# A change to a kernel

A Trainium2 kernel in raw Bass. Each change is traced through the code before it is run; then its result is given, and at the end why.

## The inputs

From the reference program:

~~~python
kernel_name = 'mk_xattn_ffn_d1_seqx_r8_2e0500'
~~~

The reference program's inputs, by name, type and shape:

~~~text
x: float32 [16, 128, 128]
ctx_1024: float32 [16, 77, 128]
L0_xattn_wq: float32 [128, 128]
L0_xattn_bq: float32 [128]
L0_xattn_wk: float32 [128, 128]
L0_xattn_bk: float32 [128]
L0_xattn_wv: float32 [128, 128]
L0_xattn_bv: float32 [128]
L0_xattn_wo: float32 [128, 128]
L0_xattn_bo: float32 [128]
L0_ffn_Wg: float32 [4, 128, 4]
L0_ffn_bg: float32 [4, 4]
L0_ffn_W1: float32 [4, 128, 512]
L0_ffn_b1: float32 [4, 512]
L0_ffn_W2: float32 [4, 512, 128]
L0_ffn_b2: float32 [4, 128]
~~~

## The kernel

This version passes the check below. Parts that the changes do not touch are left out, as marked.

~~~python
from contextlib import ExitStack
import concourse.bass as bass
# ... lines 3 to 8 stand in the diff
P = 128
EPS = 1e-5
def xattn_moe(nc, x, ctx_t, w_qkv, w_o, b_qk, b_v, b_o, wg, bg, w1, b1, w2, b2, out):
    NB, S, D = x.shape
    KEYS = ctx_t.shape[1] // NB
    KPAD = KEYS + KEYS % 2
    H, DH = 16, 8
    G, J = 4, 4
    QUAD = 4
    QT, QK = QUAD * S, QUAD * KEYS
    NQ = NB // QUAD
    HH = H // 2
    E, R = b2.shape[1], wg.shape[1] // b2.shape[1]
    FC = b1.shape[1] // E
    T = NB * S // 2
    TG = T // P
    STEPS = E * FC
    RS = 2 * STEPS
    HALF = 512
# ... lines 28 to 33 stand in the diff
        def sem(name):
            return stack.enter_context(nc.semaphore(name))
        ident = sb("ident", [P, P])
        wqkv = sb("wqkv", [P, 3, D])
        wqkv_hi = sb("wqkv_hi", [P, 3, D], F32R)
        wqkv_lo = sb("wqkv_lo", [P, 3, D], F32R)
        wo = sb("wo", [P, D])
        bqk = sb("bqk", [P, 2])
        bv = sb("bv", [KEYS, D])
        bo = sb("bo", [P, D])
        head_mask = sb("head_mask", [P, J])
        wgs = sb("wgs", [P, R * E])
        bgs = sb("bgs", [P, R * E])
        w1_hi = sb("w1_hi", [P, STEPS * P], F32R)
        w1_lo = sb("w1_lo", [P, STEPS * P], F32R)
        w2_hi = sb("w2_hi", [P, STEPS * P], F32R)
# ... lines 50 to 115 stand in the diff
        s_y, s_stt, s_acc, s_chi, s_split = sem("s_y"), sem("s_stt"), sem("s_acc"), sem("s_chi"), sem("s_split")
        s_tanh2 = sem("s_tanh2")
        s_gl, s_gate, s_arg, s_tanh, s_cw = sem("s_gl"), sem("s_gate"), sem("s_arg"), sem("s_tanh"), sem("s_cw")
        s_cwp, s_cwt, s_row, s_cwb = sem("s_cwp"), sem("s_cwt"), sem("s_row"), sem("s_cwb")
        s_ftp, s_fin, s_out = sem("s_ftp"), sem("s_fin"), sem("s_out")
        logit = sb("logit", [P, TG, E])
        hi2 = sb("hi2", [P, TG, 2])
        lo2 = sb("lo2", [P, TG, 2])
# ... lines 124 to 130 left out
        tanh = sb("tanh", [P, TG, E])
        cw = sb("cw", [P, P])
        cw_t = sb("cw_t", [E * TG, P])
        ps_h = ps[:, 0:4].rearrange("p (s b) c -> p s (b c)", s=2)
        ps_y = ps[:, 4:6]
        block = stack.enter_context(nc.Block())
        def wait_apart(eng, semaphore, value):
            eng.wait_ge(semaphore, value)
# ... lines 139 to 145 stand in the diff
            sp.dma_start(w1s.rearrange("p (e f) -> p e f", e=E), w1.rearrange("e h f -> h e f")).then_inc(s_in_f, 16)
            for dst, src in ((wgs[:], wg), (bgs[:], bg[None, :].to_broadcast([P, R * E])), (b1s[:], b1), (b2s[:], b2)):
                sp.dma_start(dst, src).then_inc(s_in_f, 16)
            sp.dma_start(w2s.rearrange("p (c h) -> p c h", h=D), w2.rearrange("(c p) h -> p c h", p=P)).then_inc(s_in_w2, 16)
            def row(n):
                sp.wait_ge(s_cwt, n + 1)
                sp.dma_start(cw_row, cw_t[:]).then_inc(s_row, 16)
            row(0)
            with sp.Fori(0, R - 1) as r:
# ... lines 155 to 157 left out
            for t in range(2):
                for i in range(2):
                    n = 2 * t + i
                    sp.wait_ge(s_fin, n + 1)
                    sp.dma_start(out.rearrange("b s d -> s b d")[:, 4 * n:4 * n + 4],
                                 xb[:, 4 * n:4 * n + 4]).then_inc(s_out, 16)
            sp.wait_ge(s_out, 64)
        @block.gpsimd
        def _(pool):
            nc.gpsimd.memset(ident[:], 0.0).then_inc(s_pool, 1)
            nc.gpsimd.memset(later[:], 0.0).then_inc(s_pool, 1)
# ... lines 169 to 175 stand in the diff
            nc.gpsimd.memset(cw[:], 0.0).then_inc(s_pool, 1)
            for e in range(E):
# ... lines 178 to 195 stand in the diff
                    nc.gpsimd.tensor_tensor(k_slot[:, slot, part], k[:, one].bitcast(F32).to_broadcast([P, J, KPAD]),
                                            head_mask[:, :, None].to_broadcast([P, J, KPAD]), ALU.mult).then_inc(s_qk_slot, 1)
# ... lines 198 to 224 stand in the diff
            def spread(t, n):
                wait_apart(pool, s_row, 16 * (n + 1))
                nc.gpsimd.partition_broadcast(cw_all[:, t].rearrange("p e t -> p (e t)"), cw_row, P)\
                    .then_inc(s_cwb, 1)
            def accumulate(r, k):
                t, y = k // STEPS, 8 * r + k // FC
                pool.wait_ge(s_stt, 2 * y + 4)
                pool.wait_ge(s_acc, y + 2)
                nc.gpsimd.tensor_tensor(cur[:, t], cur[:, t], y_w[:, (k // FC) % 2], ALU.add).then_inc(s_acc, 1)
            def split(r, t):
                n = 2 * r + t
                wait_apart(pool, s_acc, 8 * r + 4 * t + 6)
                nc.gpsimd.tensor_copy(cur_hi[:, t], cur[:, t]).then_inc(s_chi, 1)
                pool.wait_ge(s_chi, n + 1)
                nc.gpsimd.tensor_tensor(cur_lo[:, t], cur[:, t], cur_hi[:, t].bitcast(F32), ALU.subtract)\
# ... lines 240 to 244 left out
                    if k == 31 and not last:
                        spread(0, 2 * r + 2)
                    accumulate(r, k)
                    if k % STEPS == STEPS - 1 and not last:
                        split(r, k // STEPS)
            spread(0, 0)
            with pool.Fori(0, R - 1) as r:
                round_(r, False)
# ... lines 253 to 276 stand in the diff
                    if not (last and n == 3):
# ... lines 278 to 292 stand in the diff
                    act.wait_ge(s_lo, m - 1)
                nc.scalar.activation(hid[:, c % 2], ps_h[:, c % 2], ACT.Gelu_apprx_tanh,
                                     bias=b1s[:, c:c + 1]).then_inc(s_gelu, 1)
                act.wait_ge(s_gelu, m + 1)
                nc.scalar.activation(hid_hi[:, c % RING], hid[:, c % 2], ACT.Copy).then_inc(s_hi, 1)
            def gate_tanh(n):
                act.wait_ge(s_arg, n + 1)
                nc.scalar.activation(tanh[:], arg[:], ACT.Tanh, scale=0.5).then_inc(s_tanh, 1)
# ... lines 301 to 306 left out
                    if k + LAG < RS or not last:
                        hidden(RS * r + k + LAG, (k + LAG) % STEPS)
            gate_tanh(0)
            for m in range(LAG):
                hidden(m, m)
            with act.Fori(0, R - 1) as r:
                round_(r, False)
            round_(R - 1, True)
        @block.vector
        def _(dve):
            dve.wait_ge(s_in_w, 96)
# ... lines 318 to 363 stand in the diff
                nc.vector.tensor_reduce(top[:, half].rearrange("p (g j) -> p g j", j=J), score, AX_X, ALU.max).then_inc(s_top, 1)
                dve.wait_ge(s_top, u + 1)
                nc.vector.tensor_tensor(probs[:, half].rearrange("p (g j) k -> p g j k", j=J), score,
                                        top[:, half].rearrange("p (g j) -> p g j", j=J)[:, :, :, None].to_broadcast([P, 2, J, KEYS]),
# ... lines 368 to 403 stand in the diff
                ins.then_inc(s_gate, 1)
                dve.wait_ge(s_gate, GATE * n + i + 1)
            def gate_logits(n, r):
                dve.wait_ge(s_gl, n + 1)
                step(n, 0, nc.vector.tensor_tensor(
                    logit[:], ps[:, 6, 0:TG * E].rearrange("p (g e) -> p g e", e=E),
                    bgs[:, bass.ds(r * E, E)][:, None, :].to_broadcast([P, TG, E]), ALU.add))
# ... lines 411 to 417 left out
            def gate_args(n):
                step(n, 7, nc.vector.tensor_tensor(arg1[:], logit[:], v12[:, 0, :, None].to_broadcast([P, TG, E]), ALU.subtract))
                step(n, 8, nc.vector.tensor_tensor(arg[:], logit[:], v12[:, 3, :, None].to_broadcast([P, TG, E]), ALU.subtract))
                nc.vector.tensor_tensor(arg[:], arg[:], arg1[:], ALU.add).then_inc(s_arg, 1)
            def gate_beats(n):
                step(n, 9, nc.vector.tensor_tensor(
                    ge[:], logit[:, :, :, None].to_broadcast([P, TG, E, E]),
                    logit[:, :, None, :].to_broadcast([P, TG, E, E]), ALU.is_ge))
                step(n, 10, nc.vector.tensor_tensor(ge[:], ge[:], later[:], ALU.mult))
                step(n, 11, nc.vector.tensor_tensor(beat[:], ge[:], ge[:].rearrange("p g e j -> p g j e"), ALU.subtract))
            def gate_wins(n):
                step(n, 12, nc.vector.tensor_tensor(wins2[:], beat[:, :, :, 0:2], beat[:, :, :, 2:4], ALU.add))
                step(n, 13, nc.vector.tensor_tensor(wins[:], wins2[:, :, :, 0], wins2[:, :, :, 1], ALU.add))
                step(n, 14, nc.vector.tensor_tensor(wins[:], wins[:], wins_needed[:], ALU.is_ge))
            def gate_weights(n):
                dve.wait_ge(s_tanh, n + 1)
                nc.vector.tensor_scalar(tanh[:], tanh[:], 0.5, 0.5, ALU.mult, ALU.add).then_inc(s_tanh2, 1)
                dve.wait_ge(s_tanh2, n + 1)
                nc.vector.tensor_tensor(cw[:, 0:E * TG].rearrange("p (e g) -> p g e", e=E), tanh[:], wins[:],
                                        ALU.mult).then_inc(s_cw, 1)
            def gate_turned(n):
                dve.wait_ge(s_cwp, n + 1)
                nc.vector.tensor_copy(cw_t[:], ps[0:E * TG, 7, 0:P]).then_inc(s_cwt, 1)
            def hidden_low(m, c):
                dve.wait_ge(s_hi, m + 1)
                nc.vector.tensor_tensor(hid_lo[:, c % RING], hid[:, c % 2], hid_hi[:, c % RING].bitcast(F32),
                                        ALU.subtract).then_inc(s_lo, 1)
            def weigh(r, k):
# ... lines 446 to 449 left out
                for h in range(2):
                    nc.vector.scalar_tensor_tensor(
                        y_w[:, (k // FC) % 2, h * HALF:(h + 1) * HALF], ps_y[:, h], b2s[:, e:e + 1],
                        cw_all[:, t, e, h * HALF:(h + 1) * HALF], ALU.add, ALU.mult).then_inc(s_stt, 1)
            def finish(n):
                dve.wait_ge(s_ftp, n + 1)
                nc.vector.tensor_tensor(xb[:, 4 * n:4 * n + 4], ps[:, 6 + n % 2].rearrange("p (b d) -> p b d", d=D),
                                        x1[:, 4 * n:4 * n + 4], ALU.add).then_inc(s_fin, 1)
# ... lines 458 to 492 left out
            with dve.Fori(0, R - 1) as r:
                round_(r, False)
            round_(R - 1, True)
            finish(2)
            finish(3)
        @block.tensor
        def _(pe):
            def product(dst, w_hi, w_lo, a_hi, a_lo, start=True, stop=True):
                nc.tensor.matmul(dst, w_hi, a_lo, start=start, stop=False)
                nc.tensor.matmul(dst, w_lo, a_hi, start=False, stop=False)
# ... lines 503 to 522 stand in the diff
                if not (isinstance(u, int) and u < 2):
                    pe.wait_ge(s_sub, u - 1)
                for step, (qp, kp) in enumerate(((0, 1), (1, 0), (0, 0))):
                    for g in (2 * half, 2 * half + 1):
                        rows = slice(32 * g, 32 * g + 32)
                        last = nc.tensor.matmul(ps_score[:, g, 0:J * KPAD], q_slot[rows, slot, qp],
                                                k_slot[rows, slot, kp].rearrange("p j k -> p (j k)"),
                                                start=(step == 0), stop=(step == 2))
                last.then_inc(s_score, 1)
            def turn_probs(u, half):
                pe.wait_ge(s_exp, u + 1)
                if not (isinstance(u, int) and u < 1):
                    pe.wait_ge(s_pt, u)
                for i in range(HH):
                    last = nc.tensor.transpose(ps_pt[:, i], probs[:, half, i], ident[:])
                last.then_inc(s_ptp, 1)
            def values(u, b, half, slot):
                pe.wait_ge(s_pt, u + 1)
                if half == 0:
                    pe.wait_ge(s_v_slot, b + 1)
                    if not (isinstance(b, int) and b < 2):
# ... lines 544 to 559 stand in the diff
            pair(0, False)
            with pe.Fori(1, NB // 2 - 1) as p:
# ... lines 562 to 581 stand in the diff
                    last = nc.tensor.matmul(ps[:, 6, i * E:(i + 1) * E], cur[:, t, i * P:(i + 1) * P],
                                            wgs[:, bass.ds(r * E, E)], start=True, stop=True)
                last.then_inc(s_gl, 1)
            def turn_gate(n):
                pe.wait_ge(s_cw, n + 1)
                nc.tensor.transpose(ps[:, 7, 0:P], cw[:], ident[:]).then_inc(s_cwp, 1)
            def first(m, c, t, n, wait_slot=True):
# ... lines 589 to 592 left out
                w = slice(c * P, (c + 1) * P)
                for h in range(2):
                    cols = slice(h * HALF, (h + 1) * HALF)
                    last = product(ps_h[:, c % 2, cols], w1_hi[:, w], w1_lo[:, w], cur_hi[:, t, cols], cur_lo[:, t, cols])
                last.then_inc(s_w1, 1)
            def second(r, k):
                c, y = k % STEPS, 8 * r + k // FC
                pe.wait_ge(s_lo, RS * r + k + 1)
                w = slice(c * P, (c + 1) * P)
                for h in range(2):
                    if c % FC == 0:
                        pe.wait_ge(s_stt, 2 * y + h + 1)
                    cols = slice(h * HALF, (h + 1) * HALF)
                    last = product(ps_y[:, h], w2_hi[:, w], w2_lo[:, w], hid_hi[:, c % RING, cols],
                                   hid_lo[:, c % RING, cols], c % FC == 0, c % FC == FC - 1)
                if c % FC == FC - 1:
                    last.then_inc(s_y, 1)
            def turn_back(n):
                t = n // 2
                pe.wait_ge(s_acc, 8 * (R - 1) + 4 * t + 6)
                for i in range(4):
                    c = (n % 2) * 4 + i
                    last = nc.tensor.transpose(ps[:, 6 + n % 2, i * P:(i + 1) * P], cur[:, t, c * P:(c + 1) * P], ident[:])
                last.then_inc(s_ftp, 1)
            def round_(r, last):
                for k in range(RS):
# ... lines 619 to 631 left out
                    if a < RS:
                        first(RS * r + a, a % STEPS, a // STEPS, 2 * r + a // STEPS)
                    elif not last:
                        first(RS * r + a, a % STEPS, 0, 2 * r + 2)
            pe.wait_ge(s_fsplit, 2)
            gate(0, 0, 0)
            for m in range(LAG):
                first(m, m, 0, 0, wait_slot=(m >= 2))
            turn_gate(0)
            with pe.Fori(0, R - 1) as r:
# ... lines 642 to 645 left out
def kernel(x, ctx_1024, L0_xattn_wq, L0_xattn_bq, L0_xattn_wk, L0_xattn_bk, L0_xattn_wv, L0_xattn_bv, L0_xattn_wo,
# ... lines 647 to 652 left out
    D = x.shape[-1]
    ctx = np.asarray(ctx_1024)
    arrays = {
        "x": laid(x),
        "ctx_t": laid(ctx.reshape(-1, D).T),
        "w_qkv": laid(np.stack([np.asarray(w).T for w in (L0_xattn_wq, L0_xattn_wk, L0_xattn_wv)], axis=1)),
        "w_o": laid(np.asarray(L0_xattn_wo).T),
# ... lines 660 to 662 left out
        "wg": laid(np.asarray(L0_ffn_Wg).transpose(1, 0, 2).reshape(D, -1)),
        "bg": laid(np.asarray(L0_ffn_bg).reshape(-1)),
        "w1": laid(L0_ffn_W1),
        "b1": laid(np.asarray(L0_ffn_b1).reshape(-1, 128).T),
        "w2": laid(np.asarray(L0_ffn_W2).reshape(-1, D)),
        "b2": laid(np.asarray(L0_ffn_b2).T),
# ... lines 669 to 676 left out
~~~

## The check

Each version is built for the chip and then run in the instruction-level simulator with its race detector on. The run must end, and the outputs must be finite and agree with the reference within bounds. A version can fail by a data race, a semaphore race, a deadlock, NaN or inf, wrong values, a read of memory that it has not written, or a refusal by the build. The simulator fills memory that was never written with NaN and refuses most reads of bytes that still belong to an earlier tile.

## Change 1, to the kernel above

~~~diff
--- before.py
+++ after.py
@@ -3,6 +3,8 @@
 from concourse import mybir
 F32 = mybir.dt.float32
 F32R = mybir.dt.float32r
+BF16 = mybir.dt.bfloat16
+F16 = mybir.dt.float16
 ALU = mybir.AluOpType
 ACT = mybir.ActivationFunctionType
 AX_X = mybir.AxisListType.X
@@ -28,6 +30,8 @@
     LAG = 3
     RING = 4
     SCALE = float(DH) ** -0.5
+    PSCALE = 2.0 ** 14
+    POOL_CONSTANTS = 15
     with ExitStack() as stack:
         def sb(name, shape, dt=F32):
             return stack.enter_context(nc.sbuf_tensor(name, shape, dt))
@@ -50,66 +54,73 @@
         w2_lo = sb("w2_lo", [P, STEPS * P], F32R)
         b1s = sb("b1s", [P, STEPS])
         b2s = sb("b2s", [P, E])
-        minus_half = sb("minus_half", [P, QUAD])
+        minus_half = sb("minus_half", [P, NB])
         later = sb("later", [P, TG, E, E])
         wins_needed = sb("wins_needed", [P, TG, E])
         xb = sb("xb", [P, NB, D])
         ctx_all = sb("ctx_all", [P, NB * KEYS])
-        stats = sb("stats", [P, QUAD, 6])
-        mean_var = sb("mean_var", [P, QUAD, 2])
-        var_eps = sb("var_eps", [P, QUAD])
-        rstd = sb("rstd", [P, QUAD])
-        xn = sb("xn", [P, QUAD, D])
-        ctx_hi = sb("ctx_hi", [P, QK], F32R)
-        ctx_lo = sb("ctx_lo", [P, QK], F32R)
-        k_full = sb("k_full", [P, QK])
+        stats = sb("stats", [P, NB, 6])
+        mean_var = sb("mean_var", [P, NB, 2])
+        var_eps = sb("var_eps", [P, NB])
+        rstd = sb("rstd", [P, NB])
+        xn = sb("xn", [P, 2, QUAD, D])
+        attn_t = ctx_all[:, 0:2 * QT].rearrange("p (s c) -> p s c", s=2)
         q_slot = sb("q_slot", [P, 2, 2, S], F32R)
         k_slot = sb("k_slot", [P, 2, 2, J, KPAD], F32R)
-        v_slot = sb("v_slot", [KEYS, 2, H, DH + 1])
+        v_slot = sb("v_slot", [KEYS, 2, H * 3 * (DH + 1)], BF16)
         top = sb("top", [P, 2, HH])
+        summed = sb("summed", [P, H, DH + 1])
         sum_inv = sb("sum_inv", [P, H])
-        attn_t = sb("attn_t", [P, QT])
         x1 = sb("x1", [P, NB, D])
         cur = sb("cur", [P, 2, T])
-        cur_hi = sb("cur_hi", [P, 2, T], F32R)
-        cur_lo = sb("cur_lo", [P, 2, T], F32R)
-        hid = sb("hid", [P, 2, T])
         def parts_of(whole, *sizes):
             at = [sum(sizes[:i]) for i in range(len(sizes) + 1)]
             assert at[-1] <= whole.shape[1]
             return [whole[:, a:b] for a, b in zip(at, at[1:])]
         shared_r = sb("shared_r", [P, 2 * RING * T], F32R)
-        q_hi, q_lo, k_hi, k_lo, xt_hi, xt_lo = parts_of(shared_r, NB * S, NB * S, NB * KPAD, NB * KPAD, QT, QT)
+        q_hi, q_lo, k_hi, k_lo = parts_of(shared_r, NB * S, NB * S, NB * KPAD, NB * KPAD)
         q_hi, q_lo, k_hi, k_lo = (a.rearrange("p (b s) -> p b s", b=NB) for a in (q_hi, q_lo, k_hi, k_lo))
         hid_hi, hid_lo = (a.rearrange("p (s t) -> p s t", s=RING) for a in parts_of(shared_r, RING * T, RING * T))
         shared = sb("shared", [P, 2 * E * T])
-        v_one, probs, probs_t, attn, q_full = parts_of(shared, NB * H * (DH + 1), H * KEYS, 2 * HH * S, NB * D, QT)
-        v_one = v_one[0:KEYS].rearrange("p (b h d) -> p b h d", b=NB, h=H)
+        v_parts, probs, probs_t, v_full = parts_of(shared, NB * H * 3 * (DH + 1) // 2, H * KEYS, 2 * HH * S, 2 * QT)
+        v_parts = v_parts[0:KEYS].bitcast(BF16).rearrange("p (b h c d) -> p b h c d", b=NB, h=H, c=3)
         probs = probs.rearrange("p (s h k) -> p s h k", s=2, h=HH)
-        probs_t = probs_t[0:KEYS].rearrange("p (s h t) -> p s h t", s=2, h=HH)
-        attn = attn.rearrange("p (b d) -> p b d", b=NB)
+        probs_t = probs_t[0:KEYS].bitcast(F16).rearrange("p (s c h t) -> p s c h t", s=2, c=2, h=HH)
+        v_full = v_full[0:KEYS].rearrange("p (s c) -> p s c", s=2)
+        attn = cur[:].rearrange("p t (b d) -> p (t b) d", d=D)
         cw_all = shared[:].rearrange("p (t e c) -> p t e c", t=2, e=E)
         w12s = sb("w12s", [P, 2 * STEPS * P])
         w1s, w2s = parts_of(w12s, STEPS * P, STEPS * P)
         cw_row = w12s[0:1, 0:E * T]
+        hid_or = sb("hid_or", [P, 2 * T])
+        hid = hid_or[:].rearrange("p (s t) -> p s t", s=2)
+        q_full, k_full = parts_of(hid_or, 2 * QT, 2 * QK)
+        q_full, k_full = q_full.rearrange("p (s c) -> p s c", s=2), k_full.rearrange("p (s c) -> p s c", s=2)
+        curs_r = sb("curs_r", [P, 4 * T], F32R)
+        cur_hi, cur_lo = (a.rearrange("p (t c) -> p t c", t=2) for a in parts_of(curs_r, 2 * T, 2 * T))
+        xt_hi, xt_lo = (a.rearrange("p (s c) -> p s c", s=2) for a in parts_of(curs_r, 2 * QT, 2 * QT))
+        ctx_r = sb("ctx_r", [P, 2 * NB * KEYS], F32R)
+        ctx_hi, ctx_lo = parts_of(ctx_r, NB * KEYS, NB * KEYS)
         x_or_y = sb("x_or_y", [P, NB * D])
         x_all = x_or_y[:].rearrange("p (b d) -> p b d", b=NB)
         y_w = x_or_y[:].rearrange("p (s t) -> p s t", s=2)
         ps = stack.enter_context(nc.psum_tensor("ps", [P, 8, 512], F32))
         ps_score = ps[:, 0:4]
         ps_pt = ps[0:KEYS, 4:6].rearrange("p b (h s) -> p (b h) s", s=S)
-        ps_o = ps[:, 6:8, 0:H * (DH + 1)].rearrange("p b (h d) -> p b h d", d=DH + 1)
-        s_in_x, s_in_w, s_in_f, s_in_w2 = sem("s_in_x"), sem("s_in_w"), sem("s_in_f"), sem("s_in_w2")
+        ps_o = ps[:, 6:8, 0:H * 3 * (DH + 1)].rearrange("p b (h c d) -> p b h c d", c=3, d=DH + 1)
+        s_in_x = [sem(f"s_in_x{q}") for q in range(NQ)]
+        s_in_w, s_in_f, s_in_w2 = sem("s_in_w"), sem("s_in_f"), sem("s_in_w2")
         s_ident, s_pool, s_mask, s_wsplit, s_fsplit = sem("s_ident"), sem("s_pool"), sem("s_mask"), sem("s_wsplit"), sem("s_fsplit")
-        s_whi, s_unread = sem("s_whi"), sem("s_unread")
+        s_whi, s_unread, s_xb = sem("s_whi"), sem("s_unread"), sem("s_xb")
         s_stats, s_mv, s_ve, s_rstd, s_xn = sem("s_stats"), sem("s_mv"), sem("s_ve"), sem("s_rstd"), sem("s_xn")
         s_xtp, s_xth, s_xtl = sem("s_xtp"), sem("s_xth"), sem("s_xtl")
         s_qp, s_qf, s_ql = sem("s_qp"), sem("s_qf"), sem("s_ql")
         s_ctxh, s_ctx, s_kp, s_kf, s_kl = sem("s_ctxh"), sem("s_ctx"), sem("s_kp"), sem("s_kf"), sem("s_kl")
-        s_vp, s_v = sem("s_vp"), sem("s_v")
+        s_vp, s_vf, s_vsplit, s_v = sem("s_vp"), sem("s_vf"), sem("s_vsplit"), sem("s_v")
         s_qk_slot, s_v_slot = sem("s_qk_slot"), sem("s_v_slot")
         s_score, s_top, s_sub, s_exp = sem("s_score"), sem("s_top"), sem("s_sub"), sem("s_exp")
-        s_ptp, s_pt, s_pv, s_inv, s_attn = sem("s_ptp"), sem("s_pt"), sem("s_pv"), sem("s_inv"), sem("s_attn")
+        s_ptp, s_pth, s_pt, s_osum = sem("s_ptp"), sem("s_pth"), sem("s_pt"), sem("s_osum")
+        s_pv, s_inv, s_attn = sem("s_pv"), sem("s_inv"), sem("s_attn")
         s_atp, s_at, s_op, s_x1 = sem("s_atp"), sem("s_at"), sem("s_op"), sem("s_x1")
         s_ctp, s_ct, s_chi3, s_cur3 = sem("s_ctp"), sem("s_ct"), sem("s_chi3"), sem("s_cur3")
         s_w1, s_gelu, s_hi, s_lo = sem("s_w1"), sem("s_gelu"), sem("s_hi"), sem("s_lo")
@@ -139,7 +150,9 @@
             eng.sem_inc(s_unread, 1)
         @block.sync
         def _(sp):
-            sp.dma_start(x_all, x.rearrange("b s d -> s b d")).then_inc(s_in_x, 16)
+            for q in range(NQ):
+                quad = slice(q * QUAD, (q + 1) * QUAD)
+                sp.dma_start(x_all[:, quad], x.rearrange("b s d -> s b d")[:, quad]).then_inc(s_in_x[q], 16)
             for dst, src in ((wqkv[:], w_qkv), (ctx_all[:], ctx_t), (wo[:], w_o), (bqk[:], b_qk),
                              (bv[:], b_v[None, :].to_broadcast([KEYS, D])), (bo[:], b_o[None, :].to_broadcast([P, D]))):
                 sp.dma_start(dst, src).then_inc(s_in_w, 16)
@@ -169,7 +182,8 @@
             pool.wait_ge(s_pool, 2)
             nc.gpsimd.affine_select(out=ident[:], in_=ident[:], compare_op=ALU.not_equal, fill=1.0, base=0,
                                     pattern=[[-1, P]], channel_multiplier=1).then_inc(s_ident, 1)
-            nc.gpsimd.memset(v_one, 1.0).then_inc(s_pool, 1)
+            nc.gpsimd.memset(v_parts[:, :, :, 0, DH], 1.0).then_inc(s_pool, 1)
+            nc.gpsimd.memset(v_parts[:, :, :, 1:3, DH], 0.0).then_inc(s_pool, 1)
             nc.gpsimd.memset(k_hi.bitcast(F32), 0.0).then_inc(s_pool, 1)
             nc.gpsimd.memset(k_lo.bitcast(F32), 0.0).then_inc(s_pool, 1)
             nc.gpsimd.memset(minus_half[:], -0.5).then_inc(s_pool, 1)
@@ -178,18 +192,29 @@
                 nc.gpsimd.memset(wins_needed[:, :, e], 2.0 - e).then_inc(s_pool, 1)
                 if e < E - 1:
                     nc.gpsimd.memset(later[:, :, e, e + 1:E], 1.0).then_inc(s_pool, 1)
-            def inverse_deviation(n):
-                wait_apart(pool, s_mv, n + 1)
-                nc.gpsimd.tensor_scalar(var_eps[:], mean_var[:, :, 1], EPS, 1.0, ALU.add, ALU.mult).then_inc(s_ve, 1)
+            def inverse_deviation(n, q):
+                quad = slice(q * QUAD, (q + 1) * QUAD)
+                pool.wait_ge(s_mv, n + 1)
+                nc.gpsimd.tensor_scalar(var_eps[:, quad], mean_var[:, quad, 1], EPS, 1.0, ALU.add, ALU.mult).then_inc(s_ve, 1)
                 pool.wait_ge(s_ve, n + 1)
-                nc.gpsimd.tensor_tensor(rstd[:], var_eps[:], minus_half[:], ALU.pow).then_inc(s_rstd, 1)
+                nc.gpsimd.tensor_tensor(rstd[:, quad], var_eps[:, quad], minus_half[:, quad], ALU.pow).then_inc(s_rstd, 1)
             pool.wait_ge(s_in_w, 96)
-            with pool.Fori(0, NQ) as q:
-                inverse_deviation(q)
-                nc.gpsimd.tensor_copy(ctx_hi[:], ctx_all[:, bass.ds(q * QK, QK)]).then_inc(s_ctxh, 1)
-                wait_apart(pool, s_ctxh, q + 1)
-                nc.gpsimd.tensor_tensor(ctx_lo[:], ctx_all[:, bass.ds(q * QK, QK)], ctx_hi[:].bitcast(F32),
-                                        ALU.subtract).then_inc(s_ctx, 1)
+            nc.gpsimd.tensor_copy(ctx_hi, ctx_all[:]).then_inc(s_ctxh, 1)
+            inverse_deviation(0, 0)
+            pool.wait_ge(s_ctxh, 1)
+            nc.gpsimd.tensor_tensor(ctx_lo, ctx_all[:], ctx_hi.bitcast(F32), ALU.subtract).then_inc(s_ctx, 1)
+            for q in range(1, NQ):
+                inverse_deviation(q, q)
+            for q in range(NQ):
+                pool.wait_ge(s_vf, q + 1)
+                full = v_full[:, q % 2].rearrange("p (b h d) -> p b h d", b=QUAD, h=H)
+                parts = [v_parts[:, q * QUAD:(q + 1) * QUAD, :, c, 0:DH] for c in range(3)]
+                for c in range(2):
+                    nc.gpsimd.tensor_copy(parts[c], full).then_inc(s_vsplit, 1)
+                    pool.wait_ge(s_vsplit, 4 * q + 2 * c + 1)
+                    nc.gpsimd.tensor_tensor(full, full, parts[c], ALU.subtract).then_inc(s_vsplit, 1)
+                    pool.wait_ge(s_vsplit, 4 * q + 2 * c + 2)
+                nc.gpsimd.tensor_copy(parts[2], full).then_inc(s_v, 1)
             def slots(b, slot):
                 one = bass.ds(b, 1)
                 for part, k in ((0, k_hi), (1, k_lo)):
@@ -198,27 +223,22 @@
                 for part, q in ((0, q_hi), (1, q_lo)):
                     nc.gpsimd.tensor_copy(q_slot[:, slot, part], q[:, one].bitcast(F32).rearrange("p b s -> p (b s)"))\
                         .then_inc(s_qk_slot, 1)
-                nc.gpsimd.tensor_copy(v_slot[:, slot], v_one[:, one].rearrange("p b h d -> p (b h) d")).then_inc(s_v_slot, 1)
+                nc.gpsimd.tensor_copy(v_slot[:, slot], v_parts[:, one].rearrange("p b h c d -> p (b h c d)")).then_inc(s_v_slot, 1)
             pool.wait_ge(s_mask, 1)
             pool.wait_ge(s_ql, NQ)
             pool.wait_ge(s_kl, NQ)
-            pool.wait_ge(s_v, NQ)
             slots(0, 0)
             slots(1, 1)
+            nc.gpsimd.tensor_tensor(xb[:], x_all, bo[:, None, :].to_broadcast([P, NB, D]), ALU.add).then_inc(s_xb, 1)
+            pool.wait_ge(s_whi, 2)
+            nc.gpsimd.tensor_tensor(w1_lo[:], w1s, w1_hi[:].bitcast(F32), ALU.subtract).then_inc(s_fsplit, 1)
+            nc.gpsimd.tensor_tensor(w2_lo[:], w2s, w2_hi[:].bitcast(F32), ALU.subtract).then_inc(s_fsplit, 1)
             with pool.Fori(1, NB // 2) as p:
                 for i in range(2):
                     wait_apart(pool, s_pv, 4 * p + 2 * i - 2)
                     slots(2 * p + i, i)
-            nc.gpsimd.tensor_tensor(xb[:], x_all, bo[:, None, :].to_broadcast([P, NB, D]), ALU.add).then_inc(s_pool, 1)
-            pool.wait_ge(s_in_f, 80)
-            nc.gpsimd.tensor_copy(w1_hi[:], w1s).then_inc(s_whi, 1)
-            pool.wait_ge(s_in_w2, 16)
-            nc.gpsimd.tensor_copy(w2_hi[:], w2s).then_inc(s_whi, 1)
-            pool.wait_ge(s_whi, 2)
-            nc.gpsimd.tensor_tensor(w1_lo[:], w1s, w1_hi[:].bitcast(F32), ALU.subtract).then_inc(s_fsplit, 1)
-            nc.gpsimd.tensor_tensor(w2_lo[:], w2s, w2_hi[:].bitcast(F32), ALU.subtract).then_inc(s_fsplit, 1)
-            with pool.Fori(0, NQ) as q:
-                inverse_deviation(q + NQ)
+            for q in range(NQ):
+                inverse_deviation(NQ + q, q)
             pool.wait_ge(s_cur3, NQ)
             pool.sem_inc(s_split, 2)
             pool.sem_inc(s_acc, 2)
@@ -253,24 +273,36 @@
             round_(R - 1, True)
         @block.scalar
         def _(act):
-            with act.Fori(0, NQ) as q:
-                act.wait_ge(s_xtp, q + 1)
-                nc.scalar.activation(xt_hi, ps[:, 6], ACT.Copy).then_inc(s_xth, 1)
-                act.wait_ge(s_qp, q + 1)
-                nc.scalar.activation(q_full, ps[:, 7], ACT.Identity, bias=bqk[:, 0:1])
-                nc.scalar.activation(q_hi[:, bass.ds(q * QUAD, QUAD)], ps[:, 7].rearrange("p (b s) -> p b s", s=S),
-                                     ACT.Identity, bias=bqk[:, 0:1]).then_inc(s_qf, 1)
-                act.wait_ge(s_kp, q + 1)
-                nc.scalar.activation(k_full[:], ps[:, 4, 0:QK], ACT.Identity, bias=bqk[:, 1:2])
-                nc.scalar.activation(k_hi[:, bass.ds(q * QUAD, QUAD), 0:KEYS],
-                                     ps[:, 4, 0:QK].rearrange("p (b s) -> p b s", s=KEYS),
-                                     ACT.Identity, bias=bqk[:, 1:2]).then_inc(s_kf, 1)
+            act.wait_ge(s_pool, POOL_CONSTANTS)
+            for i in range(NQ + 1):
+                if i < NQ:
+                    quad = slice(i * QUAD, (i + 1) * QUAD)
+                    act.wait_ge(s_kp, i + 1)
+                    if i >= 2:
+                        act.wait_ge(s_kl, i - 1)
+                    nc.scalar.activation(k_full[:, i % 2], ps[:, 2 + i % 2, 0:QK], ACT.Identity, bias=bqk[:, 1:2])
+                    nc.scalar.activation(k_hi[:, quad, 0:KEYS], ps[:, 2 + i % 2, 0:QK].rearrange("p (b s) -> p b s", s=KEYS),
+                                         ACT.Identity, bias=bqk[:, 1:2]).then_inc(s_kf, 1)
+                    act.wait_ge(s_xtp, i + 1)
+                    if i >= 2:
+                        act.wait_ge(s_qp, i - 1)
+                    nc.scalar.activation(xt_hi[:, i % 2], ps[:, i % 2], ACT.Copy).then_inc(s_xth, 1)
+                if i >= 1:
+                    q = i - 1
+                    act.wait_ge(s_qp, q + 1)
+                    if q >= 2:
+                        act.wait_ge(s_ql, q - 1)
+                    nc.scalar.activation(q_full[:, q % 2], ps[:, 6 + q % 2], ACT.Identity, bias=bqk[:, 0:1])
+                    nc.scalar.activation(q_hi[:, q * QUAD:i * QUAD], ps[:, 6 + q % 2].rearrange("p (b s) -> p b s", s=S),
+                                         ACT.Identity, bias=bqk[:, 0:1]).then_inc(s_qf, 1)
             def exp(u, half):
                 act.wait_ge(s_sub, u + 1)
                 nc.scalar.activation(probs[:, half], probs[:, half], ACT.Exp, scale=SCALE).then_inc(s_exp, 1)
             def keep_probs_t(u, half):
                 act.wait_ge(s_ptp, u + 1)
-                nc.scalar.activation(probs_t[:, half], ps_pt, ACT.Copy).then_inc(s_pt, 1)
+                if not (isinstance(u, int) and u < 2):
+                    act.wait_ge(s_pv, u - 1)
+                nc.scalar.activation(probs_t[:, half, 0], ps_pt, ACT.Copy, scale=PSCALE).then_inc(s_pth, 1)
             def pair(p, last):
                 for n in range(4):
                     u = 4 * p + n
@@ -278,15 +310,25 @@
                         exp(u + 1, (n + 1) % 2)
                     keep_probs_t(u, n % 2)
             exp(0, 0)
-            with act.Fori(0, NB // 2 - 1) as p:
+            act.wait_ge(s_in_f, 80)
+            nc.scalar.activation(w1_hi[:], w1s, ACT.Copy).then_inc(s_whi, 1)
+            act.wait_ge(s_in_w2, 16)
+            nc.scalar.activation(w2_hi[:], w2s, ACT.Copy).then_inc(s_whi, 1)
+            pair(0, False)
+            with act.Fori(1, NB // 2 - 1) as p:
                 pair(p, False)
             pair(NB // 2 - 1, True)
-            with act.Fori(0, NQ) as q:
-                act.wait_ge(s_atp, q + 1)
-                nc.scalar.activation(attn_t[:], ps[:, 6], ACT.Copy).then_inc(s_at, 1)
-                act.wait_ge(s_ctp, q + 1)
-                nc.scalar.activation(cur[:].rearrange("p t c -> p (t c)")[:, bass.ds(q * QT, QT)], ps[:, 5],
-                                     ACT.Copy).then_inc(s_ct, 1)
+            for i in range(NQ + 2):
+                if i < NQ:
+                    act.wait_ge(s_atp, i + 1)
+                    if i >= 2:
+                        act.wait_ge(s_op, i - 1)
+                    nc.scalar.activation(attn_t[:, i % 2], ps[:, i % 2], ACT.Copy).then_inc(s_at, 1)
+                if i >= 2:
+                    q = i - 2
+                    act.wait_ge(s_ctp, q + 1)
+                    nc.scalar.activation(cur[:].rearrange("p t c -> p (t c)")[:, q * QT:(q + 1) * QT], ps[:, 4 + q % 2],
+                                         ACT.Copy).then_inc(s_ct, 1)
             def hidden(m, c):
                 act.wait_ge(s_w1, m + 1)
                 if not (isinstance(m, int) and m < 2):
@@ -318,46 +360,48 @@
             nc.vector.tensor_copy(wqkv_hi[:], wqkv[:]).then_inc(s_wsplit, 1)
             dve.wait_ge(s_wsplit, 1)
             nc.vector.tensor_tensor(wqkv_lo[:], wqkv[:], wqkv_hi[:].bitcast(F32), ALU.subtract).then_inc(s_wsplit, 1)
-            def moments(n, src):
-                for i in range(QUAD):
-                    last = nc.vector.bn_stats(stats[:, i], src(i))
+            def moments(n, q, src):
+                for i in range(q * QUAD, (q + 1) * QUAD):
+                    last = nc.vector.bn_stats(stats[:, i], src[:, i])
                 last.then_inc(s_stats, 1)
-                wait_apart(dve, s_stats, n + 1)
-                for i in range(QUAD):
+                dve.wait_ge(s_stats, n + 1)
+                for i in range(q * QUAD, (q + 1) * QUAD):
                     last = nc.vector.bn_aggr(mean_var[:, i], stats[:, i])
                 last.then_inc(s_mv, 1)
-            def normalise(n, src):
+            def normalise(n, q, src):
                 dve.wait_ge(s_rstd, n + 1)
                 for i in range(QUAD):
-                    last = nc.vector.tensor_scalar(xn[:, i], src(i), mean_var[:, i, 0:1], rstd[:, i:i + 1],
+                    b = q * QUAD + i
+                    last = nc.vector.tensor_scalar(xn[:, q % 2, i], src[:, b], mean_var[:, b, 0:1], rstd[:, b:b + 1],
                                                    ALU.subtract, ALU.mult)
                 last.then_inc(s_xn, 1)
-            dve.wait_ge(s_ident, 1)
-            nc.vector.tensor_reduce(head_mask[:], ident[:].rearrange("p (g j d) -> p j g d", g=G, j=J),
-                                    mybir.AxisListType.XY, ALU.add).then_inc(s_mask, 1)
-            dve.wait_ge(s_in_x, 16)
-            dve.wait_ge(s_pool, 14)
-            with dve.Fori(0, NQ) as q:
-                def x_of(i):
-                    return x_all[:, bass.ds(q * QUAD + i, 1)].rearrange("p b d -> p (b d)")
-                moments(q, x_of)
-                normalise(q, x_of)
-                dve.wait_ge(s_xth, q + 1)
-                nc.vector.tensor_tensor(xt_lo, ps[:, 6], xt_hi.bitcast(F32), ALU.subtract).then_inc(s_xtl, 1)
-                dve.wait_ge(s_qf, q + 1)
-                nc.vector.tensor_tensor(q_lo[:, bass.ds(q * QUAD, QUAD)], q_full.rearrange("p (b s) -> p b s", s=S),
-                                        q_hi[:, bass.ds(q * QUAD, QUAD)].bitcast(F32), ALU.subtract).then_inc(s_ql, 1)
-                dve.wait_ge(s_kf, q + 1)
-                nc.vector.tensor_tensor(k_lo[:, bass.ds(q * QUAD, QUAD), 0:KEYS],
-                                        k_full[:].rearrange("p (b s) -> p b s", s=KEYS),
-                                        k_hi[:, bass.ds(q * QUAD, QUAD), 0:KEYS].bitcast(F32), ALU.subtract).then_inc(s_kl, 1)
-                dve.wait_ge(s_vp, q + 1)
-                for i in range(QUAD):
-                    last = nc.vector.tensor_tensor(
-                        v_one[:, bass.ds(q * QUAD + i, 1), :, 0:DH].rearrange("p b h d -> p (b h) d"),
-                        ps[0:KEYS, 5, i * D:(i + 1) * D].rearrange("p (h d) -> p h d", d=DH),
-                        bv[:].rearrange("p (h d) -> p h d", d=DH), ALU.add)
-                last.then_inc(s_v, 1)
+            for i in range(NQ + 2):
+                if i < NQ:
+                    dve.wait_ge(s_in_x[i], 16)
+                    moments(i, i, x_all)
+                if 1 <= i <= NQ:
+                    q = i - 1
+                    if q >= 2:
+                        dve.wait_ge(s_xtp, q - 1)
+                    normalise(q, q, x_all)
+                    dve.wait_ge(s_xth, q + 1)
+                    nc.vector.tensor_tensor(xt_lo[:, q % 2], ps[:, q % 2], xt_hi[:, q % 2].bitcast(F32),
+                                            ALU.subtract).then_inc(s_xtl, 1)
+                if i >= 2:
+                    q = i - 2
+                    quad = slice(q * QUAD, (q + 1) * QUAD)
+                    dve.wait_ge(s_kf, q + 1)
+                    nc.vector.tensor_tensor(k_lo[:, quad, 0:KEYS], k_full[:, q % 2].rearrange("p (b s) -> p b s", s=KEYS),
+                                            k_hi[:, quad, 0:KEYS].bitcast(F32), ALU.subtract).then_inc(s_kl, 1)
+                    dve.wait_ge(s_vp, q + 1)
+                    if q >= 2:
+                        dve.wait_ge(s_v, q - 1)
+                    nc.vector.tensor_tensor(v_full[:, q % 2].rearrange("p (b d) -> p b d", d=D),
+                                            ps[0:KEYS, 4 + q % 2].rearrange("p (b d) -> p b d", d=D),
+                                            bv[:, None, :].to_broadcast([KEYS, QUAD, D]), ALU.add).then_inc(s_vf, 1)
+                    dve.wait_ge(s_qf, q + 1)
+                    nc.vector.tensor_tensor(q_lo[:, quad], q_full[:, q % 2].rearrange("p (b s) -> p b s", s=S),
+                                            q_hi[:, quad].bitcast(F32), ALU.subtract).then_inc(s_ql, 1)
             def softmax_shift(u, half):
                 score = ps_score[:, 2 * half:2 * half + 2, 0:G * KPAD].rearrange("p g (j k) -> p g j k", k=KPAD)[:, :, :, 0:KEYS]
                 dve.wait_ge(s_score, u + 1)
@@ -368,36 +412,51 @@
                                         ALU.subtract).then_inc(s_sub, 1)
             def scale_values(b, slot):
                 dve.wait_ge(s_pv, 2 * b + 2)
-                nc.vector.reciprocal(sum_inv[:], ps_o[:, slot, :, DH]).then_inc(s_inv, 1)
+                nc.vector.tensor_reduce(summed[:], ps_o[:, slot].rearrange("p h c d -> p h d c"), AX_X, ALU.add).then_inc(s_osum, 1)
+                dve.wait_ge(s_osum, b + 1)
+                nc.vector.reciprocal(sum_inv[:], summed[:, :, DH]).then_inc(s_inv, 1)
                 dve.wait_ge(s_inv, b + 1)
                 at = attn[:, b] if isinstance(b, int) else attn[:, bass.ds(b, 1)].rearrange("p b d -> p (b d)")
-                nc.vector.tensor_tensor(at.rearrange("p (h d) -> p h d", d=DH), ps_o[:, slot, :, 0:DH],
+                nc.vector.tensor_tensor(at.rearrange("p (h d) -> p h d", d=DH), summed[:, :, 0:DH],
                                         sum_inv[:, :, None].to_broadcast([P, H, DH]), ALU.mult).then_inc(s_attn, 1)
+            def low_part(u, half):
+                dve.wait_ge(s_pth, u + 1)
+                nc.vector.scalar_tensor_tensor(probs_t[:, half, 1], ps_pt, PSCALE, probs_t[:, half, 0], ALU.mult,
+                                               ALU.subtract).then_inc(s_pt, 1)
             def pair(p, first):
                 for n in range(4):
-                    softmax_shift(4 * p + n, n % 2)
-                    if n % 2 == 0 and not (first and n == 0):
+                    if not (first and n == 0):
+                        softmax_shift(4 * p + n, n % 2)
+                        low_part(4 * p + n - 1, (n + 1) % 2)
+                    if n % 2 == 1 and not (first and n == 1):
                         scale_values(2 * p - 1 + n // 2, (n // 2 + 1) % 2)
+            softmax_shift(0, 0)
             pair(0, True)
             with dve.Fori(1, NB // 2) as p:
                 pair(p, False)
+            low_part(2 * NB - 1, 1)
             scale_values(NB - 1, 1)
-            dve.wait_ge(s_pool, 15)
-            with dve.Fori(0, NQ) as q:
-                def x1_of(i):
-                    return x1[:, bass.ds(q * QUAD + i, 1)].rearrange("p b d -> p (b d)")
-                dve.wait_ge(s_op, q + 1)
-                nc.vector.tensor_tensor(x1[:, bass.ds(q * QUAD, QUAD)], ps[:, 7].rearrange("p (b d) -> p b d", d=D),
-                                        xb[:, bass.ds(q * QUAD, QUAD)], ALU.add).then_inc(s_x1, 1)
-                wait_apart(dve, s_x1, q + 1)
-                moments(NQ + q, x1_of)
-                normalise(NQ + q, x1_of)
-                dve.wait_ge(s_ct, q + 1)
-                nc.vector.tensor_copy(cur_hi[:].rearrange("p t c -> p (t c)")[:, bass.ds(q * QT, QT)], ps[:, 5]).then_inc(s_chi3, 1)
-                dve.wait_ge(s_chi3, q + 1)
-                nc.vector.tensor_tensor(cur_lo[:].rearrange("p t c -> p (t c)")[:, bass.ds(q * QT, QT)], ps[:, 5],
-                                        cur_hi[:].rearrange("p t c -> p (t c)")[:, bass.ds(q * QT, QT)].bitcast(F32),
-                                        ALU.subtract).then_inc(s_cur3, 1)
+            dve.wait_ge(s_xb, 1)
+            cur_hi_all, cur_lo_all = (a.rearrange("p t c -> p (t c)") for a in (cur_hi, cur_lo))
+            for i in range(NQ + 1):
+                if i < NQ:
+                    quad = slice(i * QUAD, (i + 1) * QUAD)
+                    dve.wait_ge(s_op, i + 1)
+                    nc.vector.tensor_tensor(x1[:, quad], ps[:, 2 + i % 2].rearrange("p (b d) -> p b d", d=D),
+                                            xb[:, quad], ALU.add).then_inc(s_x1, 1)
+                    dve.wait_ge(s_x1, i + 1)
+                    moments(NQ + i, i, x1)
+                if i >= 1:
+                    q = i - 1
+                    cols = slice(q * QT, (q + 1) * QT)
+                    if q >= 2:
+                        dve.wait_ge(s_ctp, q - 1)
+                    normalise(NQ + q, q, x1)
+                    dve.wait_ge(s_ct, q + 1)
+                    nc.vector.tensor_copy(cur_hi_all[:, cols], ps[:, 4 + q % 2]).then_inc(s_chi3, 1)
+                    dve.wait_ge(s_chi3, q + 1)
+                    nc.vector.tensor_tensor(cur_lo_all[:, cols], ps[:, 4 + q % 2], cur_hi_all[:, cols].bitcast(F32),
+                                            ALU.subtract).then_inc(s_cur3, 1)
             dve.sem_inc(s_stt, 2)
             GATE = 15
             def step(n, i, ins):
@@ -503,20 +562,31 @@
                 return nc.tensor.matmul(dst, w_hi, a_hi, start=False, stop=stop)
             pe.wait_ge(s_ident, 1)
             pe.wait_ge(s_wsplit, 2)
-            with pe.Fori(0, NQ) as q:
-                pe.wait_ge(s_xn, q + 1)
-                for i in range(QUAD):
-                    last = nc.tensor.transpose(ps[:, 6, i * S:(i + 1) * S], xn[:, i], ident[:])
-                last.then_inc(s_xtp, 1)
-                pe.wait_ge(s_ctx, q + 1)
-                product(ps[:, 4, 0:QK], wqkv_hi[:, 1], wqkv_lo[:, 1], ctx_hi[:], ctx_lo[:]).then_inc(s_kp, 1)
-                for i in range(QUAD):
-                    keys = slice(i * KEYS, (i + 1) * KEYS)
-                    last = product(ps[0:KEYS, 5, i * D:(i + 1) * D], ctx_hi[:, keys], ctx_lo[:, keys],
-                                   wqkv_hi[:, 2], wqkv_lo[:, 2])
-                last.then_inc(s_vp, 1)
-                pe.wait_ge(s_xtl, q + 1)
-                product(ps[:, 7], wqkv_hi[:, 0], wqkv_lo[:, 0], xt_hi, xt_lo).then_inc(s_qp, 1)
+            pe.wait_ge(s_ctx, 1)
+            for i in range(NQ + 1):
+                if i < NQ:
+                    quad = slice(i * QK, (i + 1) * QK)
+                    if i >= 2:
+                        pe.wait_ge(s_kf, i - 1)
+                        pe.wait_ge(s_vf, i - 1)
+                        pe.wait_ge(s_xtl, i - 1)
+                    product(ps[:, 2 + i % 2, 0:QK], wqkv_hi[:, 1], wqkv_lo[:, 1], ctx_hi[:, quad], ctx_lo[:, quad])\
+                        .then_inc(s_kp, 1)
+                    for b in range(QUAD):
+                        keys = slice((i * QUAD + b) * KEYS, (i * QUAD + b + 1) * KEYS)
+                        last = product(ps[0:KEYS, 4 + i % 2, b * D:(b + 1) * D], ctx_hi[:, keys], ctx_lo[:, keys],
+                                       wqkv_hi[:, 2], wqkv_lo[:, 2])
+                    last.then_inc(s_vp, 1)
+                    pe.wait_ge(s_xn, i + 1)
+                    for b in range(QUAD):
+                        last = nc.tensor.transpose(ps[:, i % 2, b * S:(b + 1) * S], xn[:, i % 2, b], ident[:])
+                    last.then_inc(s_xtp, 1)
+                if i >= 1:
+                    q = i - 1
+                    if q >= 2:
+                        pe.wait_ge(s_qf, q - 1)
+                    pe.wait_ge(s_xtl, q + 1)
+                    product(ps[:, 6 + q % 2], wqkv_hi[:, 0], wqkv_lo[:, 0], xt_hi[:, q % 2], xt_lo[:, q % 2]).then_inc(s_qp, 1)
             def scores(u, b, half, slot):
                 if half == 0:
                     pe.wait_ge(s_qk_slot, 4 * b + 4)
@@ -544,16 +614,19 @@
                         pe.wait_ge(s_attn, b - 1)
                 for i in range(HH):
                     h = half * HH + i
-                    last = nc.tensor.matmul(ps_o[:, slot, h], probs_t[:, half, i], v_slot[:, slot, h], start=True, stop=True)
+                    for part in range(2):
+                        last = nc.tensor.matmul(ps_o[:, slot, h].rearrange("p c d -> p (c d)"), probs_t[:, half, part, i],
+                                                v_slot[:, slot, h * 3 * (DH + 1):(h + 1) * 3 * (DH + 1)],
+                                                start=(part == 0), stop=(part == 1))
                 last.then_inc(s_pv, 1)
             def pair(p, last):
                 for n in range(4):
                     u = 4 * p + n
+                    if not (last and n >= 2):
+                        scores(u + 2, 2 * p + n // 2 + 1, n % 2, (n // 2 + 1) % 2)
                     if not (last and n == 3):
                         turn_probs(u + 1, (n + 1) % 2)
                     values(u, 2 * p + n // 2, n % 2, n // 2)
-                    if not (last and n >= 2):
-                        scores(u + 2, 2 * p + n // 2 + 1, n % 2, (n // 2 + 1) % 2)
             scores(0, 0, 0, 0)
             scores(1, 0, 1, 0)
             turn_probs(0, 0)
@@ -562,20 +635,30 @@
                 pair(p, False)
             pair(NB // 2 - 1, True)
             pe.wait_ge(s_attn, NB)
-            for q in range(NQ):
-                for i in range(QUAD):
-                    last = nc.tensor.transpose(ps[:, 6, i * S:(i + 1) * S],
-                                               attn[:, q * QUAD + i], ident[:])
-                last.then_inc(s_atp, 1)
-                pe.wait_ge(s_at, q + 1)
-                for i in range(QUAD):
-                    last = nc.tensor.matmul(ps[:, 7, i * D:(i + 1) * D], attn_t[:, i * S:(i + 1) * S], wo[:],
-                                            start=True, stop=True)
-                last.then_inc(s_op, 1)
-                pe.wait_ge(s_xn, NQ + q + 1)
-                for i in range(QUAD):
-                    last = nc.tensor.transpose(ps[:, 5, i * S:(i + 1) * S], xn[:, i], ident[:])
-                last.then_inc(s_ctp, 1)
+            for i in range(NQ + 2):
+                if i < NQ:
+                    if i >= 2:
+                        pe.wait_ge(s_at, i - 1)
+                    for b in range(QUAD):
+                        last = nc.tensor.transpose(ps[:, i % 2, b * S:(b + 1) * S], attn[:, i * QUAD + b], ident[:])
+                    last.then_inc(s_atp, 1)
+                if 1 <= i <= NQ:
+                    q = i - 1
+                    pe.wait_ge(s_at, q + 1)
+                    if q >= 2:
+                        pe.wait_ge(s_x1, q - 1)
+                    for b in range(QUAD):
+                        last = nc.tensor.matmul(ps[:, 2 + q % 2, b * D:(b + 1) * D], attn_t[:, q % 2, b * S:(b + 1) * S],
+                                                wo[:], start=True, stop=True)
+                    last.then_inc(s_op, 1)
+                if i >= 2:
+                    q = i - 2
+                    pe.wait_ge(s_xn, NQ + q + 1)
+                    if q >= 2:
+                        pe.wait_ge(s_cur3, q - 1)
+                    for b in range(QUAD):
+                        last = nc.tensor.transpose(ps[:, 4 + q % 2, b * S:(b + 1) * S], xn[:, q % 2, b], ident[:])
+                    last.then_inc(s_ctp, 1)
             def gate(t, n, r):
                 pe.wait_ge(s_split, n + 1)
                 for i in range(TG):
~~~

### Trace

1. Hunks in order.
   - Dtypes BF16/F16, `PSCALE`, `POOL_CONSTANTS = 15`.
   - Buffers: per-batch statistics, two-slot `xn`, `attn_t` over `ctx_all`, BF16 `v_slot`/`v_parts`, F16 `probs_t`, `v_full`, `attn` over `cur`; `hid_or`, `curs_r`, `ctx_r` carry aliases. `ps_o` gets three parts.
   - Semaphores: `s_in_x` becomes a list; `s_xb`, `s_vf`, `s_vsplit`, `s_pth`, `s_osum` are new.
   - Sync: four x loads.
   - Pool: two `v_parts` memsets, unrolled deviation, one context split, value split, xb and w_lo work moved earlier.
   - Scalar: pipelined prologue, `w1_hi`/`w2_hi` copies, scaled probabilities, pipelined tail.
   - Vector: the prologue is rewritten, then `low_part`, summed outputs, tail.
   - Tensor: prologue on banks 0 to 7, two-part values, reordered pair, pipelined tail.

2. Sizes. `HALF = 512` with two halves gives T = 1024, and a QT of 512 gives S = 128, NB = 16, NQ = 4. `shared` holds 2\*4\*1024 = 8192 words. The new parts take 3456 + 16\*KEYS + 2048 + 1024, which allows KEYS up to 104; the old ones took 6912 + 16\*KEYS and allowed 80. `hid_or` holds 2048 and needs 1024 + 8\*KEYS. `ps_o` uses 16\*27 = 432 of 512 words in a bank. These parts fit. `attn_t` needs 16\*KEYS >= 1024, so KEYS of at least 64.

3. SBUF space. With KEYS supposed at 77, R at 4 and STEPS at 16, the printed tensors add up roughly as follows: `shared` and `shared_r` 65,536, the four split weights 32,768, `w12s` 16,384, `curs_r` 16,384, five 8 KiB tensors (`xb`, `x1`, `cur`, `hid_or`, `x_or_y`) 40,960, `ctx_r` 9,856, `ctx_all` 4,928, `k_slot` 4,992, `wqkv` and its splits 4,608, `xn` 4,096, and small ones near 9,600. That is about 210,100 bytes, plus the gate temporaries of lines 124 to 130, left out, perhaps 1,800. The usable space is about 212,800. The total is tight but under on these assumptions; it cannot be formed exactly.

4. Does `POOL_CONSTANTS` match? Increments on `s_pool`: ident 1, later 2, two `v_parts` memsets 4, k_hi and k_lo 6, minus_half 7, cw 8, four wins_needed 12, three later 15. The xb addition now increments `s_xb`. Fifteen is exactly the sum. The scalar engine's `act.wait_ge(s_pool, POOL_CONSTANTS)` therefore orders the `k_hi` memset before its write, and `k_lo` is written by vector only after `s_kf`, which follows that wait.

5. Do the prologue slots collide? Transposes go to `ps[:, i % 2]`; at i = 2 tensor waits `s_xtl >= 1`, and the vector read of bank 0 is the instruction that raises it. Its wait covers the scalar read through `s_xth`. Banks 2 and 3 are reused behind `s_kf`, 4 and 5 behind `s_vf`, 6 and 7 behind `s_qf`. `xn` slot 0 at q = 2 waits `s_xtp >= 1`. `xt_hi` at i = 2 waits `s_qp >= 1`, which also protects `xt_lo`. `k_full` waits `s_kl`, `q_full` waits `s_ql`, `v_full` waits `s_v`. No open reuse appears.

6. Can the prologue cycle? Tensor at i = 2 needs `s_vf >= 1`. Vector reaches it at its i = 2, after `s_xth >= 2`, `s_kf >= 1`, `s_vp >= 1`. Scalar gives `s_xth = 2` at its i = 1, from tensor's transposes at i = 1, which wait only `s_xn >= 2`. Pool supplies `s_vf`'s follow-up `s_v` only after `inverse_deviation(3, 3)`, which needs `s_mv = 4`. Vector raises that at i = 3 and first waits `s_v >= 1` at i = 4. At i = 5, `s_v >= 2` needs `s_vf = 2`, raised at i = 3. The prologue drains with `s_ql = 4`, `s_kl = 4`.

7. Value split on pool: each copy and subtract pair is separated by waits on `s_vsplit` 4q+1 to 4q+4, and `v_slot`'s copy is issued after these waits except for the last `tensor_copy(parts[2], full)`, which raises `s_v` to 4. The removed `pool.wait_ge(s_v, NQ)` leaves that one without a wait before `slots(0, 0)`. The partition mapping is the same core's own, and the Trainium skill's GPSIMD page describes stale reads for partitions a different core wrote; here partitions match. This is at most a later question.

8. After the prologue, pool executes the kept line `pool.wait_ge(s_mask, 1)`. Which instruction raises `s_mask`? In the earlier version it is vector's `nc.vector.tensor_reduce(head_mask[:], ident[:]...).then_inc(s_mask, 1)`, behind `dve.wait_ge(s_ident, 1)`. The vector hunk removes both lines. Its added lines run from `def moments` through the `s_ql` increment, and none names `head_mask` or `s_mask`.

9. Is the producer moved elsewhere? The pool hunks have memsets, the affine select, `inverse_deviation`, the context split, the value split, xb and w_lo. The scalar hunks have only activations. Tensor cannot write SBUF. The sync hunk has only the x loads. `head_mask` appears only in its declaration and as an input in `slots`. The printed vector lines before the hunk's changed lines are `dve.wait_ge(s_in_w, 96)`, the `wqkv_hi` copy, `dve.wait_ge(s_wsplit, 1)` and the `wqkv_lo` subtract.

10. Could a left-out line supply it? Those are unchanged lines, and the earlier version already had its increment in the removed place. The vector lines 458 to 492 come after `finish` is defined, hence after the attention code. Vector first reaches `softmax_shift(0, 0)`, which waits `s_score >= 1`. Tensor's `scores` waits `s_qk_slot >= 4`, raised only in `slots`, behind the `s_mask` wait. So a late increment on vector would not help either.

11. State at the stop: pool on `s_mask >= 1` with value 0; tensor on `s_qk_slot >= 4` with 0; vector on `s_score >= 1`; scalar in `exp(0, 0)` on `s_sub >= 1`; sync on `s_cwt`. No engine can move.

12. Remaining places, briefly. `low_part` reads PSUM once and F16 SBUF once, which is legal, and writes SBUF. `keep_probs_t` from u = 2 waits `s_pv >= u - 1`. These run only after the stop in step 11.

13. Weighing. The lost mask reduction is met on every schedule, right after the projections, and nothing before it shows a race or a bad value. The tight space total of step 3 is the only thing that could come earlier, and it appears to fit. The missing `s_v` wait of step 7 ranks below, since pool stops before `slots`. The forecast is a hang with pool waiting on `s_mask`.

Verdict before the run: it deadlocks (chance of passing: 2 in 100).

### Result

The version deadlocked.

~~~text
DeadlockException: Deadlock detected!
simulate(): machine quiescent with 60 timeline(s) still parked — deadlock:
  core 0 I-1105: parked on SemWait { wait: SyncWait { sync_type: semaphore, id: 137, ant_name: Some("s_score"), wait_mode: sem_ge_imm, wait_value: Some(1), wait_reg: None }, receive_overhead_ns: 7 }
  core 0 I-181: parked on SemWait { wait: SyncWait { sync_type: semaphore, id: 109, ant_name: Some("s_mask"), wait_mode: sem_ge_imm, wait_value: Some(1), wait_reg: None }, receive_overhead_ns: 8 }
  core 0 I-1962: parked on SemWait { wait: SyncWait { sync_type: semaphore, id: 135, ant_name: Some("s_qk_slot"), wait_mode: sem_ge_imm, wait_value: Some(4), wait_reg: None }, receive_overhead_ns: 29 }
[cut]
~~~

## Trying a fix

Steps 8 to 11 found it: I-181 is pool's `s_mask` wait for 1, I-1962 tensor's `s_qk_slot` wait for 4, I-1105 vector's `s_score` wait for 1. The remaining list is cut. The removed reduction must return before vector's first score wait.

~~~diff
--- before.py
+++ after.py
@@ -376,4 +376,7 @@
                                                    ALU.subtract, ALU.mult)
                 last.then_inc(s_xn, 1)
+            dve.wait_ge(s_ident, 1)
+            nc.vector.tensor_reduce(head_mask[:], ident[:].rearrange("p (g j d) -> p j g d", g=G, j=J),
+                                    mybir.AxisListType.XY, ALU.add).then_inc(s_mask, 1)
             for i in range(NQ + 2):
                 if i < NQ:
~~~

Pool raises `s_ident` before any wait on vector, so the reduction runs, fills `head_mask` and raises `s_mask` to 1; `slots` then releases tensor. No buffer or semaphore is added. The attention and tail, hidden until now, run for the first time. The removed `s_v` wait is the main doubt, but vector's own `s_v` waits cover quad 0 through `s_ql`, and later slots follow `s_pv`. Chance of passing: 88 in 100.

The patched version passed the check.

The run confirms that the restored reduction releases pool's `s_mask` wait, and that the attention and tail after it pass; the patched version was not run on a chip. The patch cures the fault: it puts back the write of `head_mask` with its increment and keeps the new pipeline. Any place on vector after the `s_ident` wait and before `softmax_shift(0, 0)` would do.

## Why change 1 failed

A wait for a value of at least 1 whose semaphore no instruction increments never ends; the rule comes from the code and the message. Before the change, vector waited on `s_ident`, reduced `ident` into `head_mask` and raised `s_mask` ahead of its projection loop, so pool's wait was met. `slots` multiplies `head_mask` into `k_slot`, so deleting the wait would have left that input unwritten. A chip would hang too: the Trainium skill's page on debugging hangs lists unsatisfiable semaphore waits as a cause.

On a chip. No run here was made on a chip.

The trace in hindsight. Steps 8 and 9 decided it and hold: the producer of `s_mask` was removed while its wait stayed. Step 11 names the three parked waits that the message prints.

Step 3 rested on guesses for KEYS, R and STEPS and on left-out gate temporaries. The result settles its doubt: the failing version was built and reached the simulator, so the space sufficed. Step 10 argued round left-out lines; the parked `s_mask` wait confirms it.

Step 7's doubt concerned the last `tensor_copy(parts[2], full)` with the removed `pool.wait_ge(s_v, NQ)`; that code stands unchanged in the patched version, which passes the check, and the later slots follow `s_pv`. For `slots(0, 0)` and `slots(1, 1)`, which read quad 0, the code gives the order: vector waits `s_v` >= 1 before it raises `s_ql` to the NQ that pool waits for.

To carry over. When a change rewrites part of an engine's code, list every `then_inc` in the removed lines and find each again in the added ones. For any not found, check whether any engine still waits on that semaphore or reads the tensor that instruction wrote.
